# A change to a kernel

A Trainium2 kernel in raw Bass. Each change is traced through the code before it is run; then its result is given, and at the end why.

## The inputs

From the reference program:

~~~python
kernel_name = 'mk_gnn_preln_d4_gnn_r8_0593c1'
~~~

The reference program's inputs, by name, type and shape:

~~~text
x: float32 [6250, 128]
src: int32 [106250]
dst: int32 [106250]
edge_attr_128: float32 [106250, 128]
node_type_3: int32 [6250]
L0_gnn_global_context: float32 [64]
L0_gnn_Wk: float32 [3, 128, 128]
L0_gnn_Wq: float32 [3, 128, 128]
L0_gnn_Wv: float32 [3, 128, 128]
L0_gnn_rel_att: float32 [8, 16, 16]
L0_gnn_rel_msg: float32 [8, 16, 16]
L0_gnn_rel_pri: float32 [8]
L0_gnn_Wa: float32 [3, 128, 128]
L0_gnn_skip: float32 [3]
L0_gnn_ln_g: float32 [128]
L0_gnn_ln_b: float32 [128]
L0_gnn_film_w: float32 [64, 256]
L0_gnn_film_b: float32 [256]
L2_gnn_W_root: float32 [128, 128]
L2_gnn_b_root: float32 [128]
L2_gnn_W_msg: float32 [128, 128]
L2_gnn_W_src: float32 [128, 128]
L2_gnn_W_dst: float32 [128, 128]
L2_gnn_W_edge: float32 [128, 128]
L3_gnn_W_l: float32 [128, 128]
L3_gnn_b_l: float32 [128]
L3_gnn_W_r: float32 [128, 128]
L3_gnn_gamma: float32 [128]
L3_gnn_beta: float32 [128]
~~~

## The kernel

This version passes the check below. Parts that the changes do not touch are left out, as marked.

~~~python
import numpy as np
import concourse.bass as bass
from concourse import mybir
from contextlib import ExitStack
F32 = mybir.dt.float32
BF16 = mybir.dt.bfloat16
I32 = mybir.dt.int32
ALU = mybir.AluOpType
ACT = mybir.ActivationFunctionType
AX = mybir.AxisListType
P = 128
D = 128
HEADS = 8
DH = D // HEADS
TYPES = 3
CTX = 64
EPS = 1e-5
ALIGN = 16
QUAD = 4
RING = 4
DEEP = 8
UNROLL = 8
GROUP = 16
NEG = -1e30
PAD_NODE = 1 << 20
# ... lines 26 to 43 left out
def wait(eng, sem, value):
    if isinstance(value, int) and value <= 0:
        return
    eng.wait_ge(sem, value)
def build(nc, sz, a):
    NB, NS, T = sz.blocks, sz.slots, sz.tiles
    NQ, PARTS = sz.quads, sz.parts
    ctx = ExitStack()
    with ctx:
        def sb(name, shape, dt=F32):
            return ctx.enter_context(nc.sbuf_tensor(name, shape, dt))
        def sem(name):
            return ctx.enter_context(nc.semaphore(name))
        def dram(name, shape, dt=F32):
            return nc.dram_tensor(name, shape, dt, kind="Internal").ap()
# ... lines 59 to 63 left out
        X = sb("X", [P, NS, D])
        H = sb("H", [P, NS, D])
        QTR = sb("QTR", [P, NS * D])
        accw = NS * (D + HEADS + 1)
        fw = sz.span + 2
        ACCR = sb("ACCR", [P, max(NS * 2 * D, accw + 3 * sz.span)])
        FLG = sb("FLG", [P, max(PARTS * fw // 2, 2 * QUAD * 2 * D + T, 3 * T)])
        MV = sb("MV", [P, RING, QUAD, D])
        G = sb("G", [P, RING * QUAD * 2 * D])
        SCR = sb("SCR", [P, 3072])
        S = sb("S", [P, RING, QUAD, P])
        ST = sb("ST", [P, 2, QUAD, P])
        REL = sb("REL", [P, T])
        SRC = sb("SRC", [P, T], I32)
        BROW = sb("BROW", [1, T], I32)
        W = sb("W", [P, TYPES * 3 * D])
        ROWS = sb("ROWS", [P, 5, D])
        ident = sb("ident", [P, P])
        identb = sb("identb", [P, P], BF16)
        iota = sb("iota", [P, P])
        MASK = sb("MASK", [P, NS, TYPES])
        ALPHA = sb("ALPHA", [P, NS])
        DEG = sb("DEG", [P, NS])
        OUTDEG = sb("OUTDEG", [P, NS])
# ... lines 88 to 90 left out
        LASTK = sb("LASTK", [1, 8], I32)
        QT = QTR[:, 0:NS * D].rearrange("p (b d) -> p b d", d=D)
        acc0 = ACCR[:, 0:accw].rearrange("p (b d) -> p b d", d=D + HEADS + 1)
        acc1 = ACCR[:, 0:NS * D].rearrange("p (b d) -> p b d", d=D)
        acc2 = ACCR[:, 0:NS * 2 * D].rearrange("p (b d) -> p b d", d=2 * D)
        STATS = ACCR[:, 0:NS * 6].rearrange("p (b k) -> p b k", k=6)
        AT = ACCR[:, accw:accw + 2 * sz.span].rearrange("p (r g e) -> p r g e", r=2, e=P)
        FMAX = ACCR[:, accw + 2 * sz.span:accw + 3 * sz.span]
        flags = FLG[:, 0:PARTS * fw // 2].bitcast(BF16).rearrange("p (m j) -> p m j", m=PARTS)
        SROW = FLG[0:1, 2 * QUAD * 2 * D:2 * QUAD * 2 * D + T].bitcast(I32)
        RHS = FLG[:, 0:2 * QUAD * 2 * D].rearrange("p (r j d) -> p r j d", r=2, j=QUAD)
        G2 = G[:, :].rearrange("p (r j d) -> p r j d", r=RING, j=QUAD)
        G1 = G[:, :].rearrange("p (r j d) -> p r j d", r=DEEP, j=QUAD)
        PSA = ctx.enter_context(nc.psum_tensor("PSA", [P, 2, QUAD, 2 * D], F32))
        PB = [ctx.enter_context(nc.psum_tensor(f"PB{i}", [P, 512], F32)) for i in range(4)]
        STP = [PB[3 * r][:, 0:256].bitcast(BF16).rearrange("p (j e) -> p j e", j=QUAD) for r in range(2)]
        QD = [PB[1 + r][:, :].rearrange("p (j d) -> p j d", j=QUAD) for r in range(2)]
        HOP = PB[3][:, 3 * P:4 * P]
        dve_done = sem("dve_done")
        consts = sem("consts")
        def edge_sems(n):
            s = {"onehot_ready": sem(f"onehot_ready_{n}")}
            if n != "scores":
                s |= {k: sem(f"{k}_{n}") for k in ("agg_done", "rows_added")}
            if n != "messages":
                s["gathered"] = [sem(f"gathered{r}_{n}") for r in range(DEEP if n in ("degree", "mean") else RING)]
            return s
        block = ctx.enter_context(nc.Block())
        reg_note = "computed on the chip from the tile's position, always in range"
        def at(i, u, d, ring=RING):
            v = u + d
            i = i + v // UNROLL if v // UNROLL else i
            v %= UNROLL
            return i * UNROLL + v, v % ring, i * (UNROLL // ring) + v // ring, v
        def valid(q):
            return not isinstance(q, int) or 0 <= q < NQ
        def steps(eng, fn, trailing):
            for u in range(UNROLL):
                fn(0, u)
            if sz.iters > 2:
                with eng.Fori(1, sz.iters - 1) as i:
                    for u in range(UNROLL):
                        fn(i, u)
            for u in range(UNROLL):
                fn(sz.iters - 1, u)
            for u in range(trailing):
                fn(sz.iters, u)
        LAG = sz.part_iters + 1
# ... lines 139 to 159 left out
        def pairs(eng, fn, trailing):
            n = NS // 2
            for r in range(4):
                fn(r, r % 2)
            if n > 3:
                with eng.Fori(2, n - 1) as i:
                    for r in range(2):
                        fn(i * 2 + r, r)
            for r in range(2):
                fn(NS - 2 + r, r)
            for r in range(trailing):
                fn(NS + r, r)
        def group_of(i, u, d):
            v = u + d
            i = i + v // UNROLL if v // UNROLL else i
            return i * (UNROLL * QUAD // GROUP) + (v % UNROLL) // QUAD
        def CLINE(k):
            return W[0:1, TYPES * D + k * P:TYPES * D + (k + 1) * P]
        def has_block(b):
            return not isinstance(b, int) or 0 <= b < NS
        class Chain:
            def __init__(self, eng, s):
                self.eng, self.sem, self.n = eng, s, 0
            def __call__(self, ins):
                ins.then_inc(self.sem, 1)
                self.n += 1
                self.eng.wait_ge(self.sem, self.n)
        def bc(ap, shape, dim):
            return ap.unsqueeze(dim).to_broadcast(shape)
        c_ready = sem("consts_ready")
        dst_loaded = sem("dst_loaded")
# ... lines 191 to 231 left out
        NE = NB + 1
        flag_dmas = HEADS * (PARTS + 1) + 1
        NC = sz.cols
        WK = 3 * D
        TC = -(-sz.edges // P)
        DSTI = G[:, 0:TC].bitcast(I32)
        DSTF = G[:, T:T + TC]
        DSTK = G[:, T:2 * T]
        SRCW = G[:, 2 * T:3 * T].bitcast(I32).rearrange("p (c e) -> p c e", c=NC)
        DSTW = G[:, 3 * T:3 * T + NC * (P + 1)].bitcast(I32).rearrange("p (c e) -> p c e", c=NC)
        SRCF = SCR[:, 0:T].rearrange("p (c e) -> p c e", c=NC)
        RELF = SCR[:, T:2 * T].rearrange("p (c e) -> p c e", c=NC)
        JUNK = SCR[:, 2 * T:2 * T + TC]
        JUNKA = G[:, 2 * T:2 * T + TC]
        VAL = SCR[:, 2 * T:3 * T].rearrange("p (c e) -> p c e", c=NC)
        STARTS = SCR[:, 2 * T:2 * T + T // 2].bitcast(BF16).rearrange("p (c e) -> p c e", c=NC)
        DKF = DSTK.rearrange("p (c e) -> p c e", c=NC)
        KEYW = G[:, 0:T].rearrange("p (c e) -> p c e", c=NC)
        q0 = [0]
        def cut(n, dt=F32):
            v = QTR[:, q0[0]:q0[0] + n]
            q0[0] += n
            return v if dt == F32 else v.bitcast(dt)
        ON_ACT = NS * 3 // 5
        half = NE // 2
# ... lines 257 to 267 left out
        M = cut(NC * NE).rearrange("p (c b) -> p c b", c=NC)
        MD = cut(NC * NE).rearrange("p (c b) -> p c b", c=NC)
        thrI = cut(NE, I32)
        iotaI = cut(P, I32)
        NTI = cut(NS, I32)
        SKIP = cut(4)
        SIG = cut(4)
        PRI8 = cut(HEADS)
        SF = S[:, :, :, :].rearrange("p r j e -> p (r j e)")
        WKT = SF[:, 0:384].rearrange("p (t d) -> p t d", t=3)
        WVT = SF[:, 384:768].rearrange("p (t d) -> p t d", t=3)
        ATTB, MSGB = SF[:, 768:896], SF[:, 896:1024]
        FILMW = SF[0:CTX, 1024:1280]
        CTXB = SF[0:CTX, 1280:1408]
        CTXC = SF[0:CTX, 1408:1409]
        W3 = W[:, :].rearrange("p (t c) -> p t c", t=TYPES)
        WA = W[:, 0:TYPES * D].rearrange("p (t c) -> p t c", t=TYPES)
        PRI = ROWS[:, 0, :]
        MB = G[:, 0:2 * WK].rearrange("p (r t d) -> p r t d", r=2, t=3)
        HT = G[:, 2 * WK:4 * WK].rearrange("p (r t d) -> p r t d", r=2, t=3)
        STG = G[:, 4 * WK:4 * WK + 4 * D].rearrange("p (r d) -> p r d", r=2)
        def proj_sems(n):
            s = {k: sem(f"{k}_{n}") for k in ("placed", "turned", "copied", "multiplied", "evacuated", "inputs")}
            if n in ("typed_qkv", "gate_nodes"):
                s["stored"] = [sem(f"stored{r}_{n}") for r in range(2)]
            return s
        proj = [proj_sems(n) for n in ("typed_qkv", "typed_out", "gate_nodes", "sage")]
        proj_w = [
# ... lines 296 to 300 left out
        def pe_proj(pe, n):
            s, (ni, w, cols) = proj[n], proj_w[n]
            pe.wait_ge(s["inputs"], 1)
            def step(b, r):
                if has_block(b):
                    pe.wait_ge(s["placed"], b + 1)
                    wait(pe, s["copied"], b - 1)
                    for t in range(ni):
                        last = nc.tensor.transpose(PB[r][:, t * P:(t + 1) * P], MB[:, r, t, :], ident[:, :])
                    last.then_inc(s["turned"], 1)
                m = b - 1
                if has_block(m):
                    pe.wait_ge(s["copied"], m + 1)
                    wait(pe, s["evacuated"], m - 1)
                    for t in range(ni):
                        last = nc.tensor.matmul(PB[2 + (1 - r)][:, 0:cols], HT[:, 1 - r, t, :], w(t),
                                                start=t == 0, stop=t == ni - 1)
                    last.then_inc(s["multiplied"], 1)
            pairs(pe, step, 1)
        def act_proj(act, n):
            s, (ni, w, cols) = proj[n], proj_w[n]
            def step(b, r):
                act.wait_ge(s["turned"], b + 1)
                wait(act, s["multiplied"], b - 1)
                nc.scalar.copy(HT[:, r, 0:ni, :].rearrange("p t d -> p (t d)"),
                               PB[r][:, 0:ni * P]).then_inc(s["copied"], 1)
            pairs(act, step, 0)
        def dve_proj(dve, n):
            s = proj[n]
            dve.sem_inc(s["inputs"], 1)
            def copy(dst, src):
                return nc.vector.tensor_scalar(dst, src, 1.0, None, ALU.mult)
            def step(b, r):
                if has_block(b):
                    wait(dve, s["turned"], b - 1)
                if n == 3 and has_block(b):
                    copy(MB[:, r, 0:1, :], QT[:, bass.ds(b, 1), :])
                if n in (2, 3) and has_block(b):
                    copy(MB[:, r, n - 2:n - 1, :], H[:, bass.ds(b, 1), :]).then_inc(s["placed"], 1)
                if n in (0, 1) and has_block(b):
                    src = H if n == 0 else acc0
                    nc.vector.tensor_tensor(
                        MB[:, r, :, :], src[:, bass.ds(b, 1), 0:D].to_broadcast([P, 3, D]),
                        MASK[:, bass.ds(b, 1), :].rearrange("p o t -> p (o t)").unsqueeze(2).to_broadcast([P, 3, D]),
                        ALU.mult).then_inc(s["placed"], 1)
                m, rm = b - 2, r
                if has_block(m):
                    dve.wait_ge(s["multiplied"], m + 1)
                    ps = PB[2 + rm]
                    row = lambda tab: tab[:, bass.ds(m, 1), :].rearrange("p o d -> p (o d)")
                    if n == 1:
                        nc.vector.tensor_tensor(row(QT), row(QT), ps[:, 0:D], ALU.add).then_inc(s["evacuated"], 1)
                        return
                    if n == 3:
                        copy(row(QT), ps[:, 0:D]).then_inc(s["evacuated"], 1)
                        return
                    if n == 0:
                        nc.vector.tensor_tensor(row(QT), ps[:, 2 * D:3 * D], PRI, ALU.mult)
                    else:
                        copy(row(QT), ps[:, 2 * D:3 * D])
                        nc.vector.tensor_tensor(row(H), row(H), ps[:, 3 * D:4 * D], ALU.add)
                    half = m // 2 if isinstance(m, int) else None
                    if isinstance(m, int):
                        wait(dve, s["stored"][rm], half * 16)
                    else:
                        dve.wait_ge(s["stored"][rm], (m - rm) * 8)
                    copy(STG[:, rm, :], ps[:, 0:2 * D]).then_inc(s["evacuated"], 1)
            pairs(dve, step, 2)
            dve.wait_ge(s["evacuated"], NS)
        def sp_proj(sp, n):
            s = proj[n]
            def step(b, r):
                sp.wait_ge(s["evacuated"], b + 1)
                sp.dma_start(tab2[bass.ds(b * P, P), :], STG[:, r, :]).then_inc(s["stored"][r], 16)
            pairs(sp, step, 0)
# ... lines 376 to 387 left out
        PROD = SCR[:, 0:1024].rearrange("p (r j d) -> p r j d", r=2, j=QUAD)
        ABUF = SCR[:, 1024:1280].rearrange("p (r c) -> p r c", r=2)
        WMW = D + HEADS + 1
        WM = SCR[:, 1280:1280 + 2 * QUAD * WMW].rearrange("p (r j d) -> p r j d", r=2, j=QUAD)
        AE = SCR[:, 2400:2656].rearrange("p (r c) -> p r c", r=2)
        ATS = SCR[:, 2656:2912].rearrange("p (r e) -> p r e", r=2)
        LOH = SCR[:, 0:1024].bitcast(BF16).rearrange("p (r j c) -> p r j c", r=RING, j=QUAD)
        HIH = SCR[:, 1024:1024 + RING * QUAD * NS // 2].bitcast(BF16).rearrange("p (r j c) -> p r j c", r=RING, j=QUAD)
        LO = FLG[:, 0:T // 2].bitcast(BF16)
        HI = FLG[:, T // 2:T].bitcast(BF16)
        SRCPM = FLG[:, T:2 * T].bitcast(I32)
        SRCTMP = FLG[:, 2 * T:3 * T].bitcast(I32)
        PRE = SCR[:, 0:1024].rearrange("p (r j d) -> p r j d", r=2, j=QUAD)
        EA = SCR[:, 1024:3072].rearrange("p (r j e) -> p r j e", r=RING, j=QUAD)
        ATP = PB[3][:, 0:P]
        AEP = PB[3][:, P:2 * P]
        HISTP = PB[2][:, 0:NS]
        def registers(eng, row, q, most):
            _, values = nc.values_load_multi_w_load_instructions(
                row[0:1, bass.ds(q * QUAD, QUAD)], engines=[eng.engine], min_val=0, max_val=most,
                skip_runtime_bounds_check_because=reg_note)
            return values
        def pool_gathers(pool, n, rows, table):
            s = ps[n]
# ... lines 412 to 426 left out
        def _(pool):
            nc.gpsimd.memset(ident[:, :], 0.0).then_inc(consts, 1)
            pool.wait_ge(consts, 1)
            nc.gpsimd.affine_select(out=ident[:, :], in_=ident[:, :], compare_op=ALU.not_equal, fill=1.0,
                                    base=0, pattern=[[-1, P]], channel_multiplier=1)
            nc.gpsimd.iota(iotaI, pattern=[[1, P]], base=0, channel_multiplier=0)
            nc.gpsimd.iota(thrI, pattern=[[P, NE]], base=0, channel_multiplier=0)
            nc.gpsimd.iota(pI, pattern=[[0, 1]], base=0, channel_multiplier=1)
            nc.gpsimd.iota(cI, pattern=[[8, NC]], base=0, channel_multiplier=0).then_inc(c_ready, 1)
            pool.wait_ge(windows_known, 1)
            pool.sem_inc(may_gather, 1)
# ... lines 438 to 459 left out
            def each(out, x, y, op):
                nc.gpsimd.tensor_tensor(out, x, y, op).then_inc(pool_added, 1)
                steps_done[0] += 1
                pool.wait_ge(pool_added, steps_done[0])
            each(QT, H[:, :, :], ALPHA[:, :].unsqueeze(2).to_broadcast(node), ALU.mult)
            each(H[:, :, :], H[:, :, :], bc(ROWS[:, 3, :], node, 1), ALU.mult)
            each(X[:, :, :], X[:, :, :], H[:, :, :], ALU.add)
            each(X[:, :, :], X[:, :, :], bc(ROWS[:, 2, :], node, 1), ALU.add)
            pool.wait_ge(table_out, 16)
            pool_gathers(pool, 2, G1, tab1)
            pool.wait_ge(proj[2]["inputs"], 1)
            each(X[:, :, :], X[:, :, :], bc(ROWS[:, 0, :], node, 1), ALU.add)
            nc.gpsimd.memset(acc2, 0.0).then_inc(acc_cleared, 1)
            for r in range(2):
# ... lines 474 to 477 left out
        def sp_edge_rows(sp):
            def step(i, u):
                q, slot, turn, _ = at(i, u, 0)
                wait(sp, gated["pre_done"], q - RING + 1)
                for j, first in enumerate(registers(sp, SROW, q, sz.edge_end)):
                    sp.dma_start(EA[:, slot, j, :], a["ea_t"][:, bass.ds(first, P)]).then_inc(ea_loaded[slot], 16)
            steps(sp, step, 0)
        def sp_layer0(sp):
            s = ps[0]
            def step(i, u, scores, messages):
                q, slot, turn, _ = at(i - LAG, u, 0)
                if messages and valid(q):
                    sp.wait_ge(mv_stored[slot], (turn + 1) * 16)
                    sp.sem_inc(may_move, 1)
                    wait(sp, weighted["weighted"], q - RING + 1)
                    sp.sem_inc(may_move, 1)
                    sp.dma_start(MV[:, slot, :, :].rearrange("p j d -> p (j d)"),
                                 mvd[bass.ds(q, 1), :, :].rearrange("o p f -> (o p) f")).then_inc(mv_loaded[slot], 16)
                q, slot, turn, _ = at(i, u, 0)
                if scores and valid(q):
                    sp.wait_ge(s["gathered"][slot], (turn + 1) * 64)
                    sp.sem_inc(may_move, 1)
                    sp.dma_start(mvd[bass.ds(q, 1), :, :].rearrange("o p (j d) -> (o p) j d", j=QUAD),
                                 G2[:, slot, :, D:2 * D]).then_inc(mv_stored[slot], 16)
            layer0_steps(sp, step)
        def row_bc(v, n):
            return v.rearrange("(o n) -> o n", o=1).to_broadcast([P, n])
        @block.sync
        def _(sp):
# ... lines 507 to 552 left out
            if left:
                sp.dma_start(a["out"][whole * P:sz.nodes, :], X[0:left, whole, :]).then_inc(out_stored, 16)
            sp.wait_ge(out_stored, 32 if left else 16)
        def bf_view(slot, j):
            return S[:, slot, j, :].bitcast(BF16)[:, 1::2]
        def pe_turn_onehot(pe, s, onehot, q, slot, par, banks):
            pe.wait_ge(onehot, q + 1)
            wait(pe, s["st_copied"], q + 1 - banks)
            for j in range(QUAD):
                last = nc.tensor.transpose(STP[par][:, j, :], bf_view(slot, j), identb[:, :])
            last.then_inc(s["st_turned"], 1)
        def pe_agg(pe, n, q, slot, par, rhs, width):
            s = ps[n]
            pe.wait_ge(s["onehot_ready"], q + 1)
            wait(pe, s["rows_added"], (q - 1) * QUAD)
            for j in range(QUAD):
                last = nc.tensor.matmul(PSA[:, par, j, 0:width], S[:, slot, j, :], rhs(j), start=True, stop=True)
            last.then_inc(s["agg_done"], 1)
        def pe_plain(pe, n):
            s = ps[n]
            def step(i, u):
                q, slot, turn, v = at(i, u, 0)
                if n == 2:
                    pe.wait_ge(hist_ready, q + 1)
                    for j in range(QUAD):
                        first = isinstance(q, int) and q == 0 and j == 0
                        final = isinstance(q, int) and q == NQ - 1 and j == QUAD - 1
                        nc.tensor.matmul(HISTP, LOH[:, slot, j, :], HIH[:, slot, j, :], start=first, stop=final,
                                         skip_group_check=True)
                _, deep, round_, _ = at(i, u, 0, DEEP)
                pe.wait_ge(s["gathered"][deep], (round_ + 1) * 64)
                pe_agg(pe, n, q, slot, v % 2, lambda j: G1[:, deep, j, :], D)
            steps(pe, step, 0)
        @block.tensor
        def _(pe):
            pe.wait_ge(counted, half + 1)
            pe.wait_ge(counted_too, NE - half)
            nc.tensor.matmul(PB[0][:, 0:NE], ones, cnt, start=True, stop=True).then_inc(totals, 1)
            pe.wait_ge(w_loaded, 16 * 13)
            for t in range(TYPES):
                nc.tensor.matmul(PB[1][:, t * D:(t + 1) * D], WKT[:, t, :], ATTB, start=True, stop=True)
                nc.tensor.matmul(PB[2][:, t * D:(t + 1) * D], WVT[:, t, :], MSGB, start=True, stop=True)
            pe.wait_ge(film_in, 1)
            nc.tensor.matmul(PB[3][:, 0:2 * D], CTXB, FILMW, start=True, stop=True).then_inc(w_combined, 1)
            pe.wait_ge(tiles_masked, 1)
            for c in range(NC):
                for k, f in enumerate((RELF, SRCF)):
                    last = nc.tensor.transpose(PB[2 * k + c // 4][:, (c % 4) * P:(c % 4 + 1) * P], f[:, c, :], ident[:, :])
            last.then_inc(tiles_turned, 1)
            pe_proj(pe, 0)
# ... lines 603 to 606 left out
            def hop(lhs, rhs, dst):
                hops[0] += 1
                pe.wait_ge(hop_in, hops[0])
                nc.tensor.matmul(dst, lhs, rhs, start=True, stop=True).then_inc(hop_out, 1)
            def carries(m):
                pe.wait_ge(s["grp_copied"], min((m + 1) * sz.chunk + 1, sz.groups))
                wait(pe, w["grp_copied"], m * sz.chunk)
                for _ in range(2):
                    for _ in range(2):
                        hop(small[:, 0:1], ident[:, :], HOP[0:1, :])
                    hop(CLINE(3), small[0:1, 3:4], HOP[:, 0:1])
                if m:
                    hop(small[:, 0:1], ident[:, :], HOP[0:1, :])
                pe.wait_ge(exp_in, m + 1)
            def step(i, u, scores, messages):
                q, slot, turn, v = at(i, u, 0)
                if scores and valid(q):
                    pe_turn_onehot(pe, s, ps[0]["onehot_ready"], q, v % 2, 0, 1)
                q, slot, turn, v = at(i, u, -1)
                if scores and valid(q):
                    pe.wait_ge(s["st_copied"], q + 1)
                    wait(pe, s["multiplied"], q - 1)
                    blocks = registers(pe, BROW, q, NB)
                    for j in range(QUAD):
                        last = nc.tensor.matmul(QD[v % 2][:, j, :], ST[:, v % 2, j, :],
                                                QT[:, bass.ds(blocks[j], 1), :].rearrange("p o d -> p (o d)"), start=True, stop=True)
                    last.then_inc(s["q_spread"], 1)
                q, slot, turn, v = at(i, u, -3)
                if scores and valid(q) and v % 4 == 3:
                    pe.wait_ge(s["reduced"], q + 1)
                    g = group_of(i, u, -3)
                    wait(pe, s["grp_copied"], g)
                    if messages:
                        wait(pe, w["grp_copied"], (i - LAG) * 2 + (1 if u == 2 else 2))
                    nc.tensor.transpose(ATP, ABUF[:, (v // 4) % 2, :], ident[:, :]).then_inc(s["grp_turned"], 1)
                q, slot, turn, v = at(i - LAG, u, 0)
                if isinstance(i, int) and i in hooks[1:] and u == 4:
                    pe.wait_ge(rescaled, hooks.index(i))
                if messages and valid(q) and v % 4 == 0:
                    g = group_of(i - LAG, u, 0)
                    pe.wait_ge(w["grp_staged"], g + 1)
                    wait(pe, w["grp_copied"], g)
                    if scores and not (isinstance(i, int) and i == sz.iters and u):
                        wait(pe, s["grp_copied"], i * 2 - 1 + (u > 0))
                    else:
                        wait(pe, s["grp_copied"], sz.groups)
                    nc.tensor.transpose(AEP, ATS[:, (v // 4) % 2, :], ident[:, :]).then_inc(w["grp_turned"], 1)
                q, slot, turn, v = at(i - LAG, u, -3)
                if messages and valid(q):
                    pe.wait_ge(w["weighted"], q + 1)
                    pe_agg(pe, 1, q, 2 + v % 2, v % 2, lambda j: WM[:, v % 2, j, :], WMW)
                if isinstance(i, int) and i in hooks[1:] and u == 3:
                    pe.wait_ge(w["grp_copied"], hooks.index(i) * sz.chunk + 1)
                    pe.wait_ge(s["grp_copied"], min(i * 2, sz.groups))
                    hop(CLINE(5), CLINE(4)[:, 24:24 + HEADS], HOP[:, 0:HEADS])
# ... lines 662 to 666 left out
            def step(i, u):
                q, slot, turn, v = at(i, u, -1)
                if valid(q):
                    blocks = registers(pe, BROW, q, NB)
                    pe.wait_ge(ea_loaded[slot], (turn + 1) * 64)
                    wait(pe, s["summed"], q - 1)
                    for j in range(QUAD):
                        nc.tensor.matmul(QD[v % 2][:, j, :], EA[:, slot, j, :], W[:, 4 * D:5 * D], start=j == 0, stop=False,
                                         skip_group_check=True)
                    pe.wait_ge(s["st_copied"], q + 1)
                    for j in range(QUAD):
                        last = nc.tensor.matmul(QD[v % 2][:, j, :], ST[:, v % 2, j, :],
                                                QT[:, bass.ds(blocks[j], 1), :].rearrange("p o d -> p (o d)"), start=False, stop=True,
                                                skip_group_check=True)
                    last.then_inc(s["pre_done"], 1)
                q, slot, turn, v = at(i, u, -3)
                if valid(q):
                    pe.wait_ge(s["multiplied"], q + 1)
                    pe_agg(pe, 3, q, slot, v % 2, lambda j: RHS[:, v % 2, j, :], 2 * D)
                q, slot, turn, v = at(i, u, 0)
                if valid(q):
                    pe_turn_onehot(pe, s, ps[3]["onehot_ready"], q, slot, v % 2, 2)
# ... lines 689 to 691 left out
        def act_copy_onehot(act, s, q, par, used, bank):
            act.wait_ge(s["st_turned"], q + 1)
            wait(act, used, q - 1)
            nc.scalar.copy(ST[:, par, :, :], STP[bank]).then_inc(s["st_copied"], 1)
        @block.scalar
        def _(act):
            turn_no = [0]
            roots = [0]
            def root(t):
                roots[0] += 1
                act.wait_ge(root_in, roots[0])
                nc.scalar.activation(t[:, :], t[:, :], ACT.Sqrt).then_inc(root_out, 1)
            def normalise(src, dst, func):
                root(st2)
                turn_no[0] += 1
                act.wait_ge(factors_known, turn_no[0])
                for b in range(ON_ACT):
                    nc.scalar.activation(dst[:, b, :], src[:, b, :], func, bias=st1[:, b:b + 1],
                                         scale=st2[:, b:b + 1]).then_inc(normed, 1)
            act.wait_ge(counted, 1)
            def count(b):
                nc.scalar.activation(JUNKA, DSTF, ACT.Sign, bias=thr_half[:, bass.ds(b, 1)], scale=-1.0,
                                     accum_out=cnt[:, bass.ds(b, 1)]).then_inc(counted_too, 1)
# ... lines 715 to 723 left out
            def exponentials(m):
                act.wait_ge(exp_in, m + 1)
                nc.scalar.activation(AT[:, m % 2, :, :], FMAX.rearrange("p (g e) -> p g e", e=P), ACT.Exp).then_inc(exp_out, 1)
                act.wait_ge(exp_out, m + 1)
                if m:
                    act.wait_ge(scale_in, m)
                    nc.scalar.activation(CLINE(4)[:, 24:24 + HEADS], CLINE(4)[:, 16:16 + HEADS], ACT.Exp).then_inc(scale_out, 1)
            def ring_group(g):
                flat = AT.rearrange("p r g e -> p (r g e)")
                return flat[:, bass.ds((g % (2 * sz.chunk)) * P, P)]
            def step(i, u, scores, messages):
                q, slot, turn, v = at(i - LAG, u, -1)
                if messages and valid(q) and v % 4 == 0:
                    act.wait_ge(w["grp_turned"], group_of(i - LAG, u, -1) + 1)
                    wait(act, w["weighted"], q - QUAD)
                    nc.scalar.copy(AE[:, (v // 4) % 2, :], AEP).then_inc(w["grp_copied"], 1)
                q, slot, turn, v = at(i - LAG, u, -2)
                if messages and valid(q):
                    wait(act, ps[1]["agg_done"], q - 1)
                    wait(act, w["grp_copied"], group_of(i - LAG, u, -2) + 1)
                    nc.scalar.copy(WM[:, v % 2, :, D:D + HEADS],
                                   AE[:, (v // 4) % 2, (v % 4) * 32:(v % 4) * 32 + 32].rearrange("p (j h) -> p j h", j=QUAD)
                                   ).then_inc(w["prob_put"], 1)
                q, slot, turn, v = at(i, u, 0)
                if scores and valid(q):
                    act_copy_onehot(act, s, q, v % 2, s["q_spread"], 0)
                q, slot, turn, v = at(i, u, -3)
                if scores and valid(q) and v % 4 == 3:
                    g = group_of(i, u, -3)
                    act.wait_ge(s["grp_turned"], g + 1)
                    nc.scalar.copy(ring_group(g), ATP).then_inc(s["grp_copied"], 1)
                q, slot, turn, v = at(i - LAG, u, 0)
                if messages and valid(q) and v % 4 == 0:
                    g = group_of(i - LAG, u, 0)
                    wait(act, w["grp_turned"], g - 1)
                    nc.scalar.copy(ATS[:, (v // 4) % 2, :], ring_group(g)).then_inc(w["grp_staged"], 1)
# ... lines 760 to 768 left out
            def step(i, u):
                q, slot, turn, v = at(i, u, 0)
                if valid(q):
                    act_copy_onehot(act, s, q, v % 2, s["pre_done"], v % 2)
                q, slot, turn, v = at(i, u, -2)
                if valid(q):
                    act.wait_ge(s["summed"], q + 1)
                    wait(act, ps[3]["agg_done"], q - 1)
                    nc.scalar.activation(RHS[:, v % 2, :, D:2 * D], PRE[:, v % 2, :, :], ACT.Sigmoid).then_inc(s["gate_done"], 1)
            steps(act, step, 2)
            normalise(X, H, ACT.Relu)
            act_proj(act, 3)
            normalise(QT, QT, ACT.Identity)
            act.wait_ge(gelu_in, 1)
            nc.scalar.activation(QT, QT, ACT.Gelu).then_inc(gelu_out, 1)
        def plain(dve, n, onehot, row_adder):
            def step(i, u):
                q, slot, turn, v = at(i, u, -2)
                add = row_adder(n, acc1, D, q, v % 2)
                add(0)
                q, slot, turn, v = at(i, u, 0)
                if valid(q):
                    onehot(n, q, slot)
                add(1)
                if valid(q) and n == 2:
                    cols = bass.ds(q * QUAD, QUAD)
                    nc.vector.tensor_tensor(LOH[:, slot, :, :], bc(iota[:, :], [P, QUAD, P], 1),
                                            LO[:, cols].unsqueeze(2).to_broadcast([P, QUAD, P]), ALU.is_equal)
                add(2)
                if valid(q) and n == 2:
                    nc.vector.tensor_tensor(HIH[:, slot, :, :], bc(iota[:, 0:NS], [P, QUAD, NS], 1),
                                            HI[:, cols].unsqueeze(2).to_broadcast([P, QUAD, NS]), ALU.is_equal
                                            ).then_inc(hist_ready, 1)
                add(3)
            steps(dve, step, 2)
            dve.wait_ge(ps[n]["rows_added"], T)
        @block.vector
        def _(dve):
            c = Chain(dve, dve_done)
            v_ = nc.vector
            def onehot(n, q, slot):
                if n == 0:
                    wait(dve, scored["st_turned"], q - 1)
                elif n == 1:
                    wait(dve, ps[1]["agg_done"], q - 1)
                else:
                    wait(dve, ps[n]["agg_done"], q - RING + 1)
                return v_.tensor_tensor(S[:, slot, :, :], bc(iota[:, :], [P, QUAD, P], 1),
                                        REL[:, bass.ds(q * QUAD, QUAD)].unsqueeze(2).to_broadcast([P, QUAD, P]),
                                        ALU.is_equal).then_inc(ps[n]["onehot_ready"], 1)
            def row_adder(n, acc, width, q, par, on=True):
                s = ps[n]
                if not (on and valid(q)):
                    return lambda j: None
                blocks = registers(dve, BROW, q, NB)
                def add(j):
                    rows = acc[:, bass.ds(blocks[j], 1), :].rearrange("p o d -> p (o d)")
                    if j == 0:
                        dve.wait_ge(s["agg_done"], q + 1)
                    wait(dve, s["rows_added"], q * QUAD + j)
                    v_.tensor_tensor(rows, rows, PSA[:, par, j, 0:width], ALU.add).then_inc(s["rows_added"], 1)
                return add
            def layer_norm(src, dst, relu=True, by=None):
                for b in range(NS):
                    v_.bn_stats(STATS[:, b, :], src[:, b, :]).then_inc(stats_taken, 1)
                norms[0] += 1
                dve.wait_ge(stats_taken, norms[0] * NS)
                mean0, sq0, mean1, sq1 = (STATS[:, :, k] for k in (1, 2, 4, 5))
                c(v_.tensor_tensor(st2[:, :], mean0, mean1, ALU.subtract))
                c(v_.tensor_tensor(st1[:, :], mean0, mean1, ALU.add))
                c(v_.tensor_tensor(sq0, sq0, sq1, ALU.add))
                c(v_.scalar_tensor_tensor(st2[:, :], st2[:, :], 0.25, st2[:, :], ALU.mult, ALU.mult))
                c(v_.scalar_tensor_tensor(st2[:, :], sq0, 1.0 / D, st2[:, :], ALU.mult, ALU.add))
                c(v_.tensor_scalar(st2[:, :], st2[:, :], EPS, None, ALU.add))
                root(st2)
                if by is not None:
                    c(v_.tensor_tensor(st2[:, :], st2[:, :], by[:, :], ALU.mult))
                c(v_.scalar_tensor_tensor(st1[:, :], st1[:, :], -0.5, st2[:, :], ALU.mult, ALU.mult))
                dve.sem_inc(factors_known, 1)
                for b in range(ON_ACT, NS):
                    v_.tensor_scalar(dst[:, b, :], src[:, b, :], st2[:, b:b + 1], st1[:, b:b + 1],
                                     ALU.mult, ALU.add).then_inc(normed_too, 1)
                dve.wait_ge(normed_too, norms[0] * (NS - ON_ACT))
                if relu:
                    c(v_.tensor_scalar(dst[:, ON_ACT:NS, :], dst[:, ON_ACT:NS, :], 0.0, None, ALU.max))
                dve.wait_ge(normed, norms[0] * ON_ACT)
            norms, roots = [0], [0]
            node = [P, NS, D]
            def root(t):
                dve.sem_inc(root_in, 1)
                roots[0] += 1
                dve.wait_ge(root_out, roots[0])
                c(v_.reciprocal(t[:, :], t[:, :]))
            def over(ap):
                return ap.unsqueeze(2).to_broadcast(node)
            def vec(k):
                return bc(ROWS[:, k, :], node, 1)
            dve.wait_ge(c_ready, 1)
            c(v_.tensor_copy(iota[:, :], iotaI))
            c(v_.tensor_copy(thr, thrI))
            c(v_.tensor_scalar(thr_half, thr, -0.5, None, ALU.add))
# ... lines 870 to 881 left out
            dve.wait_ge(totals, 1)
            c(v_.tensor_copy(bf[:, 0:half], PB[0][:, 0:half]))
            c(v_.tensor_scalar(bf[:, half:NE], PB[0][:, half:NE], 0.5, float(P * TC) / 2, ALU.mult, ALU.add))
            c(v_.tensor_copy(bi, bf))
            c(v_.tensor_scalar(bi, bi, 4, 4, ALU.logical_shift_right, ALU.logical_shift_left))
# ... lines 887 to 904 left out
            for m in range(1, PARTS):
                c(v_.tensor_scalar(off, grp, float(m * sz.chunk), float((GROUP - 1) * sz.chunk), ALU.is_ge, ALU.mult))
                c(v_.tensor_tensor(tpos, tpos, off, ALU.add))
            c(v_.tensor_tensor(M, bc(cum, [P, NC, NE], 1), tpos.unsqueeze(2).to_broadcast([P, NC, NE]), ALU.is_le))
            c(v_.tensor_reduce(bt, M, AX.X, ALU.add))
            c(v_.tensor_scalar(bt, bt, -1.0, None, ALU.add))
            c(v_.tensor_tensor(MD, M, bc(delta, [P, NC, NE], 1), ALU.mult))
            c(v_.tensor_reduce(st, MD, AX.X, ALU.add))
            c(v_.scalar_tensor_tensor(st, tpos, float(P), st, ALU.mult, ALU.add))
# ... lines 914 to 932 left out
            dve.wait_ge(w_combined, 1)
            c(v_.tensor_copy(W3[:, :, 0:D], PB[1][:, 0:3 * D].rearrange("p (t d) -> p t d", t=3)))
            c(v_.tensor_copy(W3[:, :, D:2 * D], PB[2][:, 0:3 * D].rearrange("p (t d) -> p t d", t=3)))
            c(v_.tensor_tensor(ROWS[:, 3:5, :].rearrange("p a d -> p (a d)"), ROWS[:, 3:5, :].rearrange("p a d -> p (a d)"),
                               PB[3][:, 0:2 * D], ALU.add))
            dve.wait_ge(x_loaded, 16)
            layer_norm(X, H)
# ... lines 940 to 946 left out
            c(v_.tensor_scalar(KEYW, KEYW, -1.0, None, ALU.add))
            c(v_.tensor_copy(prev.unsqueeze(2), DSTW[:, :, 0:1]))
            c(v_.tensor_tensor(STARTS[:, :, 1:P], KEYW[:, :, 1:P], KEYW[:, :, 0:P - 1], ALU.not_equal))
            c(v_.tensor_tensor(STARTS[:, :, 0:1], KEYW[:, :, 0:1], prev.unsqueeze(2), ALU.not_equal))
            c(v_.tensor_scalar(STARTS, STARTS, NEG, None, ALU.mult))
            c(v_.tensor_copy(kI.unsqueeze(2), KEYW[:, :, P - 1:P]))
            c(v_.memset(flags[:, :, sz.span:sz.span + 1], NEG))
            dve.sem_inc(tiles_masked, 1)
            dve.wait_ge(tiles_turned, 1)
            for k, dst in enumerate((REL, SRC)):
                for h in range(-(-NC // 4)):
                    n = min(4, NC - 4 * h) * P
                    c(v_.tensor_copy(dst[:, 4 * h * P:4 * h * P + n], PB[2 * k + h][:, 0:n]))
            dve.wait_ge(tiles_stored, 64)
            dve_proj(dve, 0)
            c(v_.tensor_tensor(MASK[:, :, :], MASK[:, :, :], ALPHA[:, :].unsqueeze(2).to_broadcast([P, NS, TYPES]), ALU.mult))
            c(v_.tensor_scalar(ALPHA[:, :], ALPHA[:, :], -1.0, 1.0, ALU.mult, ALU.add))
            c(v_.tensor_tensor(ROWS[:, 1, :], ROWS[:, 1, :], ROWS[:, 3, :], ALU.mult))
            c(v_.tensor_tensor(ROWS[:, 2, :], ROWS[:, 2, :], ROWS[:, 3, :], ALU.mult))
            c(v_.tensor_tensor(ROWS[:, 2, :], ROWS[:, 2, :], ROWS[:, 4, :], ALU.add))
            s, w = scored, weighted
            c(v_.memset(WM[:, :, :, D + HEADS:D + HEADS + 1], 1.0))
            hops = [0]
            def hop():
                dve.sem_inc(hop_in, 1)
                hops[0] += 1
                dve.wait_ge(hop_out, hops[0])
            def to_row(column, dst):
                c(v_.tensor_copy(small[:, 0:1], column))
                hop()
                c(v_.tensor_copy(dst, HOP[0:1, :].rearrange("o (t h) -> o h t", h=HEADS)))
# ... lines 978 to 1026 left out
            def rescale(m):
# ... lines 1028 to 1031 left out
                c(v_.scalar_tensor_tensor(CLINE(4)[:, 34:35], CLINE(4)[:, 33:34], -float(P), CLINE(4)[:, 35:36], ALU.mult, ALU.add))
                c(v_.tensor_scalar(CLINE(5), iota[0:1, :], CLINE(4)[:, 34:35], None, ALU.is_equal))
                dve.wait_ge(scale_out, m)
                c(v_.tensor_scalar(CLINE(4)[:, 24:24 + HEADS], CLINE(4)[:, 24:24 + HEADS], -1.0, None, ALU.add))
# ... lines 1036 to 1043 left out
            def step(i, u, scores, messages):
                q, slot, turn, v = at(i, u, 0)
                if scores and valid(q):
                    onehot(0, q, v % 2)
                q, slot, turn, v = at(i - LAG, u, -4)
                add = row_adder(1, acc0, WMW, q, v % 2, messages)
                add(0)
                qm, mslot, mturn, mv = at(i - LAG, u, -2)
                weigh = messages and valid(qm)
                if weigh:
                    onehot(1, qm, 2 + mv % 2)
                add(1)
                q, slot, turn, v = at(i, u, -2)
                score = scores and valid(q)
                if score:
                    dve.wait_ge(s["q_spread"], q + 1)
                    dve.wait_ge(ps[0]["gathered"][slot], (turn + 1) * 64)
                    wait(dve, s["reduced"], q - 1)
                    v_.tensor_tensor(PROD[:, v % 2, :, :], G2[:, slot, :, 0:D], QD[v % 2], ALU.mult).then_inc(s["multiplied"], 1)
                add(2)
                if weigh:
                    dve.wait_ge(mv_loaded[mslot], (mturn + 1) * 16)
                    dve.wait_ge(w["prob_put"], qm + 1)
                    wait(dve, ps[1]["agg_done"], qm - 1)
                    probs = AE[:, (mv // 4) % 2, (mv % 4) * 32:(mv % 4) * 32 + 32]
                    v_.tensor_tensor(
                        WM[:, mv % 2, :, 0:D].rearrange("p j (h d) -> p j h d", h=HEADS),
                        MV[:, mslot, :, :].rearrange("p j (h d) -> p j h d", h=HEADS),
                        probs.rearrange("p (j h) -> p j h", j=QUAD).unsqueeze(3).to_broadcast([P, QUAD, HEADS, DH]),
                        ALU.mult).then_inc(w["weighted"], 1)
                add(3)
                if score:
                    dve.wait_ge(s["multiplied"], q + 1)
                    if v % 4 == 0:
                        wait(dve, s["grp_turned"], group_of(i, u, -2) - 1)
                    v_.tensor_reduce(ABUF[:, (v // 4) % 2, (v % 4) * 32:(v % 4) * 32 + 32].rearrange("p (j h) -> p j h", j=QUAD),
                                     PROD[:, v % 2, :, :].rearrange("p j (h d) -> p j h d", h=HEADS), AX.X, ALU.add
                                     ).then_inc(s["reduced"], 1)
                if isinstance(i, int) and i in hooks[1:] and u == 3:
                    dve.wait_ge(ps[1]["rows_added"], hooks.index(i) * sz.chunk * GROUP)
                    rescale(hooks.index(i))
                    dve.sem_inc(rescaled, 1)
            layer0_steps(dve, step, maxima)
            dve.sem_inc(w_free, 1)
            dve.wait_ge(ps[1]["rows_added"], T)
            c(v_.tensor_copy(DEG[:, :], acc0[:, :, D + HEADS:D + HEADS + 1].rearrange("p b o -> p (b o)")))
            probs = acc0[:, :, D:D + HEADS]
            c(v_.tensor_scalar(probs, probs, 0.5, None, ALU.max))
            c(v_.reciprocal(probs, probs))
            for h in range(HEADS):
                c(v_.tensor_tensor(acc0[:, :, h * DH:(h + 1) * DH], acc0[:, :, h * DH:(h + 1) * DH],
                                   acc0[:, :, D + h:D + h + 1].to_broadcast([P, NS, DH]), ALU.mult))
            dve.wait_ge(w_next, 16)
            dve.wait_ge(pool_added, 4)
            dve_proj(dve, 1)
            layer_norm(QT, QT, relu=False)
            c(v_.tensor_tensor(QT, QT, vec(1), ALU.mult))
            c(v_.tensor_tensor(X[:, :, :], X[:, :, :], QT, ALU.add))
            c(v_.tensor_scalar(ALPHA[:, :], DEG[:, :], 1.0, 1.0, ALU.add, ALU.max))
            root(ALPHA)
            layer_norm(X, H, by=ALPHA)
            dve.sem_inc(table_made, 1)
            c(v_.tensor_copy(acc1, H[:, :, :]))
            dve.wait_ge(hist_in, 16)
            c(v_.tensor_scalar(SRCTMP, SRCPM, P - 1, None, ALU.bitwise_and))
            c(v_.tensor_copy(LO, SRCTMP))
            c(v_.tensor_scalar(SRCTMP, SRCPM, 7, None, ALU.logical_shift_right))
            c(v_.tensor_copy(HI, SRCTMP))
            plain(dve, 2, onehot, row_adder)
            c(v_.tensor_scalar(OUTDEG[:, :], HISTP, 1.0, 1.0, ALU.add, ALU.max))
            root(OUTDEG)
            c(v_.tensor_tensor(acc1, acc1, over(OUTDEG[:, :]), ALU.mult))
            c(v_.tensor_tensor(X[:, :, :], X[:, :, :], acc1, ALU.add))
            layer_norm(X, H)
            dve.wait_ge(w_next, 16 * 7)
            dve_proj(dve, 2)
            dve.wait_ge(acc_cleared, 2)
            s = gated
            def step(i, u):
                q, slot, turn, v = at(i, u, -4)
                add = row_adder(3, acc2, 2 * D, q, v % 2)
                q, slot, turn, v = at(i, u, -3)
                if valid(q):
                    dve.wait_ge(s["gate_done"], q + 1)
                    v_.tensor_tensor(RHS[:, v % 2, :, 0:D], G2[:, slot, :, D:2 * D], RHS[:, v % 2, :, D:2 * D],
                                     ALU.mult).then_inc(s["multiplied"], 1)
                add(0)
                q, slot, turn, v = at(i, u, -2)
                if valid(q):
                    dve.wait_ge(s["pre_done"], q + 1)
                    dve.wait_ge(ps[3]["gathered"][slot], (turn + 1) * 64)
                    wait(dve, s["gate_done"], q - 1)
                    v_.tensor_tensor(PRE[:, v % 2, :, :], QD[v % 2], G2[:, slot, :, 0:D], ALU.add).then_inc(s["summed"], 1)
                add(1)
                q, slot, turn, v = at(i, u, 0)
                if valid(q):
                    onehot(3, q, slot)
                add(2)
                add(3)
            steps(dve, step, 4)
            dve.wait_ge(ps[3]["rows_added"], T)
            dve.wait_ge(pool_added, 5)
            norm, summed = acc2[:, :, D:2 * D], acc2[:, :, 0:D]
            c(v_.tensor_scalar(norm, norm, 1e-6, None, ALU.max))
            c(v_.reciprocal(norm, norm))
            c(v_.tensor_tensor(summed, summed, norm, ALU.mult))
            c(v_.tensor_tensor(summed, summed, H[:, :, :], ALU.add))
            c(v_.tensor_tensor(X[:, :, :], X[:, :, :], summed, ALU.add))
            layer_norm(X, H)
            dve.sem_inc(table_made, 1)
            c(v_.memset(acc1, 0.0))
            plain(dve, 4, onehot, row_adder)
            c(v_.tensor_scalar(st1[:, :], DEG[:, :], 1.0, None, ALU.max))
            c(v_.reciprocal(st1[:, :], st1[:, :]))
            c(v_.tensor_tensor(QT, acc1, over(st1[:, :]), ALU.mult))
            dve.wait_ge(w_next, 16 * 12)
            dve_proj(dve, 3)
            c(v_.tensor_tensor(QT, QT, vec(0), ALU.add))
            layer_norm(QT, QT, relu=False)
            c(v_.tensor_tensor(QT, QT, vec(1), ALU.mult))
            c(v_.tensor_tensor(QT, QT, vec(2), ALU.add))
            dve.sem_inc(gelu_in, 1)
            dve.wait_ge(gelu_out, 1)
            c(v_.tensor_tensor(X[:, :, :], X[:, :, :], QT, ALU.add))
            dve.sem_inc(x_final, 1)
def kernel(x, src, dst, edge_attr_128, node_type_3, **w):
    import concourse.bacc as _bacc
# ... lines 1171 to 1176 left out
    def padded(v, n, value):
        out = np.full((n,) + v.shape[1:], value, v.dtype)
        out[:v.shape[0]] = v
        return out
    def windows(v, value, before=0):
        v = np.concatenate([np.full(before, value, v.dtype), padded(v, sz.edge_end + P, value)])
        return cont(np.lib.stride_tricks.sliding_window_view(v, P + before)[::ALIGN])
    def by_head(m):
        out = np.zeros((D, D), m.dtype)
        for h in range(HEADS):
            out[h * DH:(h + 1) * DH, h * DH:(h + 1) * DH] = m[h]
        return out
    arrays = {
        "x": padded(x, rows, 0),
# ... lines 1191 to 1207 left out
    for name, v in arrays.items():
        feeds[f"in_{name}"] = cont(v)
        a[name] = nc.dram_tensor(f"in_{name}", v.shape, mybir.dt.from_np(v.dtype), kind="ExternalInput").ap()
    a["out"] = nc.dram_tensor("out_x", (sz.nodes, D), F32, kind="ExternalOutput").ap()
    build(nc, sz, a)
    return _run(nc, [feeds], core_ids=[0]).results[0]["out_x"]
~~~

## The check

Each version is built for the chip and then run in the instruction-level simulator with its race detector on. The run must end, and the outputs must be finite and agree with the reference within bounds. A version can fail by a data race, a semaphore race, a deadlock, NaN or inf, wrong values, a read of memory that it has not written, or a refusal by the build. The simulator fills memory that was never written with NaN and refuses most reads of bytes that still belong to an earlier tile. The race detector takes semaphore waits and drains, with what follows from them, as order. Queue order serves between TensorE's matmuls and transposes, except in the row-tile case below; on another engine it does not order a compute instruction's write after an earlier compute instruction's read, whatever the distance. It also counts as data races, when nothing orders them, two engines on one PSUM bank and 32-partition quadrant, reads included; two matmuls from different row tiles of one tiling mode into one bank and quadrant; and two Pool instructions in which different Q7 cores both read or both write the same 16 partitions, the cores being counted from each operand's start partition. A wait on an engine's compute instruction covers its earlier compute instructions. Most reads of SBUF or PSUM bytes last written under another tensor's name are refused, padding included.

## Change 1, to the kernel above

~~~diff
--- before.py
+++ after.py
@@ -106,6 +106,7 @@
         STP = [PB[3 * r][:, 0:256].bitcast(BF16).rearrange("p (j e) -> p j e", j=QUAD) for r in range(2)]
         QD = [PB[1 + r][:, :].rearrange("p (j d) -> p j d", j=QUAD) for r in range(2)]
         HOP = PB[3][:, 3 * P:4 * P]
+        IOTAP = PB[0][:, 2 * P:3 * P]
         dve_done = sem("dve_done")
         consts = sem("consts")
         def edge_sems(n):
@@ -792,11 +793,11 @@
                 add(1)
                 if valid(q) and n == 2:
                     cols = bass.ds(q * QUAD, QUAD)
-                    nc.vector.tensor_tensor(LOH[:, slot, :, :], bc(iota[:, :], [P, QUAD, P], 1),
+                    nc.vector.tensor_tensor(LOH[:, slot, :, :], bc(IOTAP, [P, QUAD, P], 1),
                                             LO[:, cols].unsqueeze(2).to_broadcast([P, QUAD, P]), ALU.is_equal)
                 add(2)
                 if valid(q) and n == 2:
-                    nc.vector.tensor_tensor(HIH[:, slot, :, :], bc(iota[:, 0:NS], [P, QUAD, NS], 1),
+                    nc.vector.tensor_tensor(HIH[:, slot, :, :], bc(IOTAP[:, 0:NS], [P, QUAD, NS], 1),
                                             HI[:, cols].unsqueeze(2).to_broadcast([P, QUAD, NS]), ALU.is_equal
                                             ).then_inc(hist_ready, 1)
                 add(3)
@@ -813,7 +814,7 @@
                     wait(dve, ps[1]["agg_done"], q - 1)
                 else:
                     wait(dve, ps[n]["agg_done"], q - RING + 1)
-                return v_.tensor_tensor(S[:, slot, :, :], bc(iota[:, :], [P, QUAD, P], 1),
+                return v_.tensor_tensor(S[:, slot, :, :], bc(IOTAP, [P, QUAD, P], 1),
                                         REL[:, bass.ds(q * QUAD, QUAD)].unsqueeze(2).to_broadcast([P, QUAD, P]),
                                         ALU.is_equal).then_inc(ps[n]["onehot_ready"], 1)
             def row_adder(n, acc, width, q, par, on=True):
@@ -959,6 +960,7 @@
                     c(v_.tensor_copy(dst[:, 4 * h * P:4 * h * P + n], PB[2 * k + h][:, 0:n]))
             dve.wait_ge(tiles_stored, 64)
             dve_proj(dve, 0)
+            c(v_.tensor_copy(IOTAP, iota[:, :]))
             c(v_.tensor_tensor(MASK[:, :, :], MASK[:, :, :], ALPHA[:, :].unsqueeze(2).to_broadcast([P, NS, TYPES]), ALU.mult))
             c(v_.tensor_scalar(ALPHA[:, :], ALPHA[:, :], -1.0, 1.0, ALU.mult, ALU.add))
             c(v_.tensor_tensor(ROWS[:, 1, :], ROWS[:, 1, :], ROWS[:, 3, :], ALU.mult))
@@ -1096,6 +1098,7 @@
             dve.wait_ge(w_next, 16)
             dve.wait_ge(pool_added, 4)
             dve_proj(dve, 1)
+            c(v_.tensor_copy(IOTAP, iota[:, :]))
             layer_norm(QT, QT, relu=False)
             c(v_.tensor_tensor(QT, QT, vec(1), ALU.mult))
             c(v_.tensor_tensor(X[:, :, :], X[:, :, :], QT, ALU.add))
@@ -1117,6 +1120,7 @@
             layer_norm(X, H)
             dve.wait_ge(w_next, 16 * 7)
             dve_proj(dve, 2)
+            c(v_.tensor_copy(IOTAP, iota[:, :]))
             dve.wait_ge(acc_cleared, 2)
             s = gated
             def step(i, u):
~~~

### Trace

1. The diff, hunk by hunk.
 - New name `IOTAP = PB[0][:, 2 * P:3 * P]`: fp32 columns 256 to 383 of the bank of `PB[0]`, no new allocation.
 - `plain`: the `LOH` and `HIH` compares read `IOTAP` instead of SBUF `iota` (n == 2 only).
 - `onehot`: the compare into `S` reads `IOTAP` for all n (0 to 4).
 - After `dve_proj(dve, 0)`, `dve_proj(dve, 1)` and `dve_proj(dve, 2)`: a chained `tensor_copy(IOTAP, iota[:, :])`.
 - No semaphore, wait or count constant changes, apart from `dve_done`, which `Chain` counts itself.

2. The alias and its legality. `PB[0]` is [P, 512] fp32, 2048 bytes per partition, one bank. `PSA` is 2*4*256*4 = 8192 bytes, four banks, and the four PB tensors take the other four. `IOTAP` spans bytes 1024 to 1535. `STP[0]` is `PB[3 * r][:, 0:256]` with r = 0, so bytes 0 to 1023 of the same bank. The bytes are disjoint; the bank is shared.
 Each changed compare has one PSUM input and one SBUF input (`REL`, `LO` or `HI`), within the one-PSUM-input limit for VectorE. The copy writes fp32 to PSUM, a 4-byte dtype. All outputs of the compares are in SBUF. Closed: no refusal shown.

3. Who writes `IOTAP` before the first read? The first `onehot(0, 0, 0)` comes in `layer0_steps`, after `dve_proj(dve, 0)` and the copy. `Chain` waits on `dve_done`, so the bytes have landed. Is the copy itself clear of `pe_proj` and `act_proj`? `dve_proj` ends with `dve.wait_ge(s["evacuated"], NS)`. Evacuation of the last block needs `multiplied` NS, which follows `copied` NS, which follows `turned` NS. All PB[0] transposes and ScalarE reads are therefore done. Closed by that wait.

4. Is the content destroyed later? In projections, transposes write `PB[r][:, t * P:(t + 1) * P]`, for t = 2 columns 256 to 383, exactly `IOTAP`. The copies after projections 0, 1 and 2 restore it. Projection 3 comes after `plain(dve, 4, ...)`, with no later `onehot`. The bf16 transposes into `STP[0]` clear only has_written bits outside their output and keep the data. Values stay right.

5. Layer 0, PE against VectorE in `PB[0]`. PE calls `pe_turn_onehot(pe, s, ps[0]["onehot_ready"], q, v % 2, 0, 1)`: par 0 always, so every transpose group writes `STP[0]`. It waits `onehot_ready >= q + 1` and `st_copied >= q`. Trip q = 0: `onehot(0, 0, 0)` increments `onehot_ready` to 1, and PE may write `PB[0]` on all four quadrants.
 VectorE goes on. In step u = 0 the score part has q = -2, invalid, and the printed step issues nothing else for scores. Step u = 1 reaches `onehot(0, 1, 1)`, whose guard is `wait(dve, scored["st_turned"], q - 1)` = wait 0, returned without an instruction. It reads `IOTAP` in `PB[0]`, partitions 0 to 127. Does anything order this read with PE's transposes for q = 0? PE needs only `onehot_ready >= 1`, which the second onehot does not gate; VectorE has no wait on `st_turned >= 1`. Nothing orders them.
 A middle trip, q = 10: VectorE waits `st_turned >= 9`, which covers groups 0 to 8. PE's group 9 may be in flight. In the same step the q = 8 score wait, `q_spread >= 9`, comes after the onehot and does not help it. The last trip, q = NQ - 1, has the same gap of one group.

6. Layer 0, ScalarE against VectorE. `act_copy_onehot(..., 0)` runs `nc.scalar.copy(ST[:, par, :, :], STP[bank])` after `st_turned >= q + 1`, reading `PB[0]`. The onehot for q + 1 waits on neither `st_copied` nor that copy. Two engines read one bank and quadrant unordered; the PSUM page of the Trainium skill says reads against reads collide too. `onehot(1, qm, 2 + mv % 2)` in the message part waits only on `ps[1]["agg_done"]`, so it can meet PE group q or its copy as well.

7. Could the omitted parts close it? `layer0_steps` and `maxima` are left out. The printed step functions hold the waits between the onehot and transposes, and at q = 0 PE is released by `onehot_ready` alone. The finding rests on those printed lines.

8. Plain passes, n = 2 and 4. PE writes `PSA` and, for n = 2, `HISTP` in PB[2]. The printed aggregation never writes `PB[0]`. The new reads meet no PE write there.

9. Gated pass. `pe_turn_onehot(..., v % 2, 2)` writes `STP[0]` in PB[0] for even q. `onehot(3, 1, 1)` waits `agg_done >= -2`, skipped, and before it the q = -1 part is invalid. PE may transpose group 0 into `PB[0]` at that time. The same conflict recurs, also with the ScalarE copy.

10. Termination. All original increments remain, and the three chained copies wait on their own completion. No deadlock arises.

11. Weighing. Values, initialisation and legality hold. The bank conflict in step 5 is met first, at the second one-hot of layer 0, and nothing orders it on any schedule; steps 6 and 9 follow. The forecast is a PSUM bank data race between the VectorE read of `IOTAP` and the TensorE transposes into `STP[0]`.

Verdict before the run: it fails with a data race (chance of passing: 3 in 100).

### Result

The version failed with a data race.

~~~text
PsumBankConflict: PSUM bank conflict (core 0): PE WRITE(PB0) and the earlier DVE READ(PB0) both use PSUM bank 4, partitions 0-31, and nothing orders them: the earlier instruction is DVE instruction #349 and engine PE is only synchronized with DVE instructions through #348.
Prior Instruction I-28185 : DVE TensorTensor out=[dt.float32@S_set+512:[[2048, 128], [1, 512]]] in=[dt.float32@PB0_set+256:[[512, 128], [0, 4], [1, 128]], dt.float32@REL_set+4:[[896, 128], [1, 4], [0, 128]]] op=AluOpType.is_equal  update:S[onehot_ready_scores]++1
Current Instruction I-15616 :  PE Matmult wait:S[onehot_ready_scores]>=1 out=[dt.bfloat16@PB0_set:[[1024, 128], [1, 128]]] in=[dt.bfloat16@identb_set:[[128, 128], [1, 128]], dt.bfloat16@S_set+1:[[4096, 128], [2, 128]]] start_tensor_calc=True stop_tensor_calc=True is_transpose=True tile_size=(128, 128) tile_position=(0, 0) 
~~~

## Trying a fix

Step 5 already found this: DVE #349 is the one-hot of q = 1 reading PB0 at element 256, while the PE transpose of group 0 waits only for onehot_ready_scores >= 1, given by #348. Steps 6 and 9 name the remaining cases. Every read of IOTAP must wait for st_copied of each group already released.

~~~diff
--- before.py
+++ after.py
@@ -810,9 +810,11 @@
             def onehot(n, q, slot):
                 if n == 0:
-                    wait(dve, scored["st_turned"], q - 1)
+                    wait(dve, scored["st_copied"], q)
                 elif n == 1:
                     wait(dve, ps[1]["agg_done"], q - 1)
                 else:
                     wait(dve, ps[n]["agg_done"], q - RING + 1)
+                    if n == 3:
+                        wait(dve, gated["st_copied"], q)
                 return v_.tensor_tensor(S[:, slot, :, :], bc(IOTAP, [P, QUAD, P], 1),
                                         REL[:, bass.ds(q * QUAD, QUAD)].unsqueeze(2).to_broadcast([P, QUAD, P]),
@@ -1054,4 +1056,6 @@
                 weigh = messages and valid(qm)
                 if weigh:
+                    qs = at(i, u, 0)[0]
+                    wait(dve, scored["st_copied"], qs + 1 if scores and valid(qs) else NQ)
                     onehot(1, qm, 2 + mv % 2)
                 add(1)
~~~

A count in st_copied follows both the transposes and the ScalarE copy, so each read comes after them; the next transposes wait for a later onehot_ready and so follow the read. The printed PE and ScalarE steps need only earlier VectorE work to reach these counts, so no cycle shows. The risks are the left-out order of layer0_steps and its hooks, and the extra register expressions. Both look small, and the plain passes never meet TensorE in PB[0]. Chance of passing: 85 in 100.

The patched version passed the check.

The run confirms that the waits order the bank in the simulator; the patched version was not run on a chip. It is a cure, and all of the change stays. It gives up the overlap of one-hots with the turn and copy of released groups. "Every read of IOTAP must wait" is too wide: the n = 2 and 4 reads need no added wait. In the gated pass an even q also waits for an odd group in `PB[3]`, more than needed. No run tested a hunk alone.

## Why change 1 failed

The deciding rule, in the check and in the Trainium skill's PSUM page, is order per bank and 32-partition quadrant, not per address, so the separate columns protect nothing. In the passing kernel the one-hot read `iota` in SBUF and never touched the bank; its guard had only slot reuse in `S` to cover.

A chip can be harmed: the same page measured TensorE writes against VectorE reads in one bank and quadrant as `PSUM_COLLISION`, status 1004, with mostly wrong data in colliding reads, in runs where the two streams overlapped in time.

The trace in hindsight. Step 5 decided it, and its counts hold: guard 0 at q = 1, and at q = 10 `st_turned >= 9` covers groups 0 to 8.

The failing result settles step 5 only. The ScalarE conflict in step 6 and the gated conflict in step 9 were not run to a report; the patched version orders both with `st_copied`. Its pass agrees with step 8, in the simulator only. Step 4 partly rests on left-out lines, the `ni` values in `proj_w`, and step 7 notes that `layer0_steps` and `maxima` are unseen.

To carry over. When a constant moves from SBUF into spare columns of a PSUM bank, list every TensorE write and ScalarE access to that bank in each pass that reads the constant. Check that a wait, or what follows from one, orders each pair that shares a 32-partition quadrant, since disjoint columns do not help, and test the first trips, where a guard such as `q - 1` is 0 and vanishes.
